# A change to a kernel

A Trainium2 kernel in raw Bass. Each change is traced through the code before it is run; then its result is given, and at the end why.

## The inputs

The reference program's inputs, by name, type and shape:

~~~text
x: float32 [8, 128, 128]
ctx_1024: float32 [8, 128, 128]
L0_attn_c_attn_w: float32 [384, 128]
L0_attn_c_attn_b: float32 [384]
L0_attn_q2l_w: float32 [32, 8]
L0_attn_q2l_b: float32 [32]
L0_attn_kv2l_w: float32 [32, 8]
L0_attn_kv2l_b: float32 [32]
L0_attn_l2o_w: float32 [8, 32]
L0_attn_l2o_b: float32 [8]
L0_attn_wqk_w: float32 [32, 32]
L0_attn_wqk_b: float32 [32]
L0_attn_cproj_w: float32 [128, 128]
L0_attn_cproj_b: float32 [128]
L0_xattn_wq_w: float32 [128, 128]
L0_xattn_wq_b: float32 [128]
L0_xattn_wk_w: float32 [128, 128]
L0_xattn_wk_b: float32 [128]
L0_xattn_wv_w: float32 [128, 128]
L0_xattn_wv_b: float32 [128]
L0_xattn_wo_w: float32 [128, 128]
L0_xattn_wo_b: float32 [128]
L0_ffn_Win: float32 [128, 64]
L0_ffn_bin_: float32 [64]
L0_ffn_W1: float32 [64, 16]
L0_ffn_b1: float32 [64, 16]
L0_ffn_W2: float32 [64, 16]
L0_ffn_b2: float32 [64]
L0_ffn_Wout: float32 [64, 128]
L0_ffn_bout: float32 [128]
L1_attn_pos_phases: float32 [2048, 128]
L1_attn_Wpv: float32 [128, 128]
L1_attn_bpv: float32 [128]
L1_attn_Wk: float32 [128, 128]
L1_attn_bk: float32 [128]
L1_attn_Wkv: float32 [128, 128]
L1_attn_bkv: float32 [128]
L1_attn_Wg1: float32 [256, 128]
L1_attn_bg1: float32 [128]
L1_attn_Wg2: float32 [128, 1]
L1_attn_bg2: float32 [1]
L1_attn_Wb1: float32 [128, 64]
L1_attn_bb1: float32 [64]
L1_attn_Wb2: float32 [64, 2]
L1_attn_bb2: float32 [2]
L1_attn_ln_g: float32 [128]
L1_attn_ln_b: float32 [128]
L1_attn_Wo: float32 [128, 128]
L1_attn_bo: float32 [128]
L1_xattn_wq: float32 [128, 128]
L1_xattn_bq: float32 [128]
L1_xattn_wk: float32 [128, 128]
L1_xattn_bk: float32 [128]
L1_xattn_wv: float32 [128, 128]
L1_xattn_bv: float32 [128]
L1_xattn_wo: float32 [128, 128]
L1_xattn_bo: float32 [128]
L1_ffn_W1: float32 [512, 128]
L1_ffn_b1: float32 [512]
L1_ffn_W2: float32 [128, 512]
L1_ffn_b2: float32 [128]
L2_attn_Wi: float32 [128, 128]
L2_attn_bi: float32 [128]
L2_attn_Wh: float32 [128, 128]
L2_attn_bh: float32 [128]
L2_xattn_WQ: float32 [128, 128]
L2_xattn_WK: float32 [128, 128]
L2_xattn_WV: float32 [128, 128]
L2_xattn_Wout: float32 [128, 128]
L2_xattn_p_param: float32 [128]
L2_xattn_shift: float32 [128]
L2_ffn_Wg: float32 [8, 128]
L2_ffn_W1: float32 [8, 512, 128]
L2_ffn_b1: float32 [8, 512]
L2_ffn_Wo: float32 [128, 256]
L2_ffn_bo: float32 [128]
L3_attn_Wq: float32 [128, 128]
L3_attn_Wk: float32 [128, 128]
L3_attn_Wv: float32 [128, 128]
L3_attn_Wo: float32 [128, 128]
L3_xattn_Wq: float32 [128, 128]
L3_xattn_bq: float32 [128]
L3_xattn_Wk: float32 [128, 128]
L3_xattn_bk: float32 [128]
L3_xattn_Wv: float32 [128, 128]
L3_xattn_bv: float32 [128]
L3_xattn_Wo: float32 [128, 128]
L3_xattn_bo: float32 [128]
L3_ffn_w_gate: float32 [512, 128]
L3_ffn_w_up: float32 [512, 128]
L3_ffn_w_down: float32 [128, 512]
~~~

## The kernel

This version passes the check below. Parts that the changes do not touch are left out, as marked.

~~~python
from contextlib import ExitStack
import numpy as np
import concourse.bass as bass
from concourse import mybir
ALU = mybir.AluOpType
ACT = mybir.ActivationFunctionType
AXIS_X = mybir.AxisListType.X
F32 = mybir.dt.float32
BF16 = mybir.dt.bfloat16
B, T, D = 8, 128, 128
H, HD = 16, 8
HH = H // 2
LAT, GROUPS = 32, 4
HB = B // 2
FF = 512
M, INNER = 64, 16
EXPERTS, EH = 8, 256
# ... lines 18 to 21 left out
KEY_PARTS = (0, 1, 0, 2, 0, 1)
TERMS, PARTS = 6, 3
# ... lines 24 to 56 left out
    def step(self, name):
        assert self.names[self.n] == name, (self.names[self.n], name)
        self.n += 1
        return 1
    def after(self, name):
        return self.base + self.names.index(name) + 1
def build(nc, packs, x_dram, ctx_dram, out_dram):
    with ExitStack() as ctx:
        def sb(name, shape, dt=F32):
            return ctx.enter_context(nc.sbuf_tensor(name, shape, dt))
        def sem(name):
            return ctx.enter_context(nc.semaphore(name))
        weights = {p: sb(f"weights_{p}", [128, WIDTH[p]]) for p in COLUMNS}
        where = {}
        for p, parts in COLUMNS.items():
            at = 0
# ... lines 73 to 75 left out
        def W(pack, name, start=0, width=None, rows=slice(0, 128)):
            at, w = where[pack, name]
# ... lines 78 to 86 left out
        moments = sb("moments", [128, B, 2])
        rstd = sb("rstd", [128, B])
        ln_eps = sb("ln_eps", [128, 1])
        ones = sb("ones", [128, 128])
# ... lines 91 to 96 stand in the diff
        weight_inverses = sb("weight_inverses", [128, 8])
        probsT = sb("probsT", [128, H, T])
        row_max = sb("row_max", [128, H])
        stack_max = sb("stack_max", [128, 2, H])
        row_rec = sb("row_rec", [128, H])
        row_rest = sb("row_rest", [128, H])
        peak_parts = sb("peak_parts", [128, PARTS * H], BF16)
        peaksT = sb("peaksT", [128, 2, T], BF16)
        mask16 = sb("mask16", [128, T], BF16)
        small = sb("small", [128, 24, 8])
        half_pi = sb("half_pi", [128, 1])
        minus_round = sb("minus_round", [128, 1])
        gelu_warm = sb("gelu_warm", [128, 1])
        ident16 = sb("ident16", [128, 128], BF16)
# ... lines 111 to 114 left out
        psum = ctx.enter_context(nc.psum_tensor("psum", [128, 8, 512], F32))
        ident = W("C", "identity")
        pe_done, act_done, vec_done, pool_done = (sem(x) for x in ("pe_done", "act_done", "vec_done", "pool_done"))
        P, A, V, G = Steps(), Steps(), Steps(), Steps()
        (qk_made, q_ready, k_ready, scores_made, half_shifted, half_exp, half_turned, half_copied, half_weighed,
         ctx_made, max_made, rec_made, biased_made) = (sem(x) for x in (
             "qk_made", "q_ready", "k_ready", "scores_made", "half_shifted", "half_exp", "half_turned", "half_copied",
             "half_weighed", "ctx_made", "max_made", "rec_made", "biased_made"))
        (half_made, half_max, part_made, peaks_split, peaks_turned, peaks_copied, turned_made, turned_biased,
         half_probs, half_kept, half_summed, sums_inverted, results_made, sums_taken, sums_turned, sums_scaled, keys_stacked) = (
            sem(x) for x in (
                "half_made", "half_max", "part_made", "peaks_split", "peaks_turned", "peaks_copied", "turned_made",
                "turned_biased", "half_probs", "half_kept", "half_summed", "sums_inverted", "results_made",
# ... lines 128 to 133 stand in the diff
        latent_taken, latent_turned = sem("latent_taken"), sem("latent_turned")
        stored, tables_cleared = sem("stored"), sem("tables_cleared")
        output = {"next": None, "here": None}
        def plan(pe=(), act=(), vec=(), pool=()):
            output["here"], output["next"] = output["next"], None
            if output["here"] is not None:
                gem, turned = output["here"]["gem"] is not None, output["here"]["turned"]
# ... lines 141 to 144 left out
        def bank(n, width=512, rows=128):
# ... lines 146 to 148 left out
        def by_batch(n, m=1):
            return psum[:, n:n + m, :].rearrange("p k (b c) -> p (k b) c", c=128)
# ... lines 151 to 160 left out
        def out_tensor(pe):
            if output["here"] is None:
                return
            gem, turned = output["here"]["gem"] is not None, output["here"]["turned"]
# ... lines 165 to 179 left out
        def out_scalar(act):
            if output["here"] is None:
                return
            bias, gem, turned = output["here"]["bias"], output["here"]["gem"], output["here"]["turned"]
# ... lines 184 to 211 left out
        LN = dict(pe=["xT0", "xT1"], act=["root", "xnT0", "xnT1"], vec=["stats", "aggr", "rstd", "xn0", "xn1"])
        def ln_vector(vec, source, target, again=""):
# ... lines 214 to 259 left out
        def half(ap, h):
            return ap[:, HB * h:HB * h + HB]
# ... lines 262 to 279 left out
        TILE = 64
        stack_rows = TERMS * HD
        query_stack, own_stack = (flat_all(scratch[:, 4 * j:4 * j + 4]).bitcast(BF16).rearrange(
            "p (q b t) -> p q b t", q=HH, b=B) for j in range(2))
        query_parts, key_parts = (flat_all(scratch[:, 16:19]).bitcast(BF16)[
            :, PARTS * B * T * j:PARTS * B * T * (j + 1)].rearrange("p (m b t) -> p m b t", m=PARTS, b=B) for j in range(2))
        query_rest, key_rest = normed, S(19)
# ... lines 287 to 295 left out
        ahead_copies = [(m, term, t) for m in range(PARTS) for term in range(TERMS) if KEY_PARTS[term] == m for t in range(2)]
# ... lines 297 to 314 left out
        def rest_ahead(pool, pack):
            home = ahead[pack]
            pool.wait_ge(parts_ahead, ahead_count(pack, 0))
            pool.tensor_tensor(flat(home["full"]), flat(home["full"]), home["parts"][0], ALU.subtract).then_inc(
                pool_done, G.step("ahead_rest"))
        def low_ahead(pool, pack):
            home = ahead[pack]
            pool.wait_ge(parts_ahead, ahead_count(pack, 1))
            pool.tensor_tensor(home["parts"][2], flat(home["full"]), home["parts"][1], ALU.subtract).then_inc(parts_ahead, 1)
# ... lines 324 to 335 left out
        def stack_ahead(queue, pack, copies):
            for m, term, t in copies:
                queue.wait_ge(parts_ahead, ahead_count(pack, m))
                queue.dma_start(ahead[pack]["stack"][TILE * t + term:TILE * t + stack_rows:TERMS],
                                as_rows(ahead[pack]["parts"][m])[TILE * t:TILE * t + TILE]).then_inc(keys_ahead, 16)
        def stacked_attention(pack, q, k, scale, q_b=None, k_b=None, wv=None, vb=None, ob=None, values=values,
                              self_attention=False, mask=None, keep=None, bias=None, prepare=False):
            made = [] if wv is None else ["v0", "v1"]
            source = normedT if self_attention else contextT
            n = stages_so_far["all"]
            done = B * n
            done_biased, done_masked = B * stages_so_far["biased"], B * stages_so_far["masked"]
            stages_so_far["all"] += 1
            stages_so_far["biased"] += bias is not None
            stages_so_far["masked"] += mask is not None
            ctx_all = normed
# ... lines 352 to 357 stand in the diff
            sums, n_mats = small[:, 0], len(ternary_weights)
# ... lines 359 to 372 stand in the diff
                return act.copy(out, source) if bias is None else act.activation(out, source, ACT.Identity, bias=bias)
            def rest(vec, out, source, bias, high):
                return vec.scalar_tensor_tensor(out=out, in0=source, scalar=0.0 if bias is None else bias, in1=high,
                                                op0=ALU.add, op1=ALU.subtract)
# ... lines 377 to 436 stand in the diff
                        for h in range(2):
                            last = pe.matmul(bank(4 + h), k, half(source, h), start=True, stop=True)
# ... lines 439 to 444 left out
                    def products_ahead():
                        for h in range(2):
                            last = pe.matmul(bank(h), W("L3", "xk"), half(contextT, h), start=True, stop=True)
                        last.then_inc(pe_done, P.step("ahead_k"))
# ... lines 449 to 454 left out
                    def scores(b, h):
                        if b == 0 and h == 0:
                            if early:
# ... lines 458 to 463 stand in the diff
                                pe.wait_ge(vec_done, V.after("mask16"))
                            if bias is not None:
                                pe.wait_ge(pool_done, G.after("bias16"))
                        if b % HB == 0 and h == 0:
                            pe.wait_ge(queries_stacked[b // HB], 16 * 2 * TERMS * (n + 1))
                        if b:
                            pe.wait_ge(half_max, 2 * (done + b) + h - 1)
                        elif h == 1 and not early:
                            pe.wait_ge(vec_done, V.after("ahead_v1"))
                        elif h == 1 and output["here"] is not None:
                            pe.wait_ge(vec_done, V.after("added1"))
                        for t in range(2):
                            if mask is not None:
                                pe.matmul(by_batch(2 * h + t), ident16[:], over_batches(mask16[:], HB), start=True, stop=False)
                            if bias is not None:
                                at = (2 * h + t) * HB * T
                                pe.matmul(bank(2 * h + t), ident16[:], bias16[:, at:at + HB * T], start=True, stop=False)
                        alone = mask is None and bias is None
                        for i in range(HB):
                            for t in range(2):
                                last = pe.matmul(by_batch(2 * h + t)[:, i], tile_of(query_stack, t, HB * h + i, b),
                                                 tile_of(key_stack, t, HB * h + i, b), start=alone,
                                                 stop=alone or i == HB - 1)
                        last.then_inc(half_made, 1)
                    def turn_peaks(b):
# ... lines 489 to 501 stand in the diff
                            else:
                                pe.wait_ge(turned_biased, 2 * (done_biased + b) + h)
                        else:
# ... lines 505 to 522 stand in the diff
                            pe.wait_ge(half_probs, 2 * (done + b) + h + 1)
                        else:
                            pe.wait_ge(half_kept, 2 * (done_masked + b) + h + 1)
                        for t in range(2):
                            for i in range(HB):
                                last = pe.matmul(psum[LAT * i:LAT * i + 2 * (HD + 1), sums_bank(b), h * T:(h + 1) * T],
                                                 values[:, b, 2 * i + h if grouped else HB * h + i, (HD + 1) * t:(HD + 1) * (t + 2)],
                                                 probsT[:, HH * h + HB * t + i], start=t == 0, stop=t == 1)
# ... lines 531 to 537 stand in the diff
                            last = pe.transpose(by_batch(7)[:, h], small_sums[:, h], ident)
                        last.then_inc(sums_turned, 1)
# ... lines 540 to 549 left out
                    for h in range(2):
                        pe.wait_ge(act_done, A.after(f"xnT{h}"))
                        if prepare and h == 1:
                            pe.wait_ge(vec_done, V.after("wclip"))
# ... lines 554 to 559 left out
                        products_ahead()
                    for b in range(2):
# ... lines 562 to 579 stand in the diff
                    if not grouped:
# ... lines 581 to 596 stand in the diff
                        if bias is None:
                            act.wait_ge(turned_made, 2 * (done + b) + h + 1)
                        else:
                            act.wait_ge(turned_biased, 2 * (done_biased + b) + h + 1)
                        if b:
                            act.wait_ge(half_summed, 2 * (done + b) + h - 1)
                        heads = slice(HH * h, HH * h + HH)
                        act.activation(flat(probsT[:, heads]),
                                       banks(4, 2) if bias is None else flat(biased_scores[:, heads]),
                                       ACT.Exp, scale=scale if bias is None else 1.0).then_inc(half_probs, 1)
                    def take_sums(b):
                        act.wait_ge(half_summed, 2 * (done + b) + 2)
                        if b:
                            act.wait_ge(sums_turned, done_turned + b)
                        act.copy(flat(small_sums), bank(6, 2 * T)).then_inc(sums_taken, 1)
                    act.wait_ge(loaded["L0_rest" if pack == "L0" else pack], 16)
                    ln_root(act)
# ... lines 614 to 637 stand in the diff
                            act_done, A.step("mean"))
                        act.activation(p_abs, W("L0", "p"), ACT.Abs).then_inc(act_done, A.step("p_abs"))
                        act.wait_ge(vec_done, V.after("moved"))
                        act.activation(p_sign, p_moved, ACT.Sign).then_inc(act_done, A.step("p_sign"))
                    act.preload_act_table(ACT.Exp)
# ... lines 643 to 650 stand in the diff
                        if prepare and b == 2:
                            act.wait_ge(vec_done, V.after("vclip"))
# ... lines 653 to 657 left out
                    if not grouped:
                        take_sums(B - 1)
                @block.gpsimd
# ... lines 661 to 667 stand in the diff
                    if ob is not None:
                        add_bias(pool, ob)
                    if bias is not None:
                        pool.tensor_scalar(bias16, bias, 1.0 / scale, None, ALU.mult).then_inc(
                            pool_done, G.step("bias16"))
                    if not early:
                        pool.wait_ge(vec_done, V.after("ahead_k"))
                        high_ahead(pool, "L3")
                        rest_ahead(pool, "L3")
                        pool.wait_ge(pool_done, G.after("ahead_rest"))
                        pool.tensor_copy(ahead["L3"]["parts"][1], flat(ahead["L3"]["full"])).then_inc(parts_ahead, 1)
                        low_ahead(pool, "L3")
                    def split(b):
                        high, mid, low = (peak_parts[:].rearrange("p (t m q) -> p t m q", t=2, m=PARTS)[:, :, j]
                                          for j in range(PARTS))
                        whole, left = (x.rearrange("p (t q) -> p t q", t=2) for x in (stack_max[:, b % 2], row_rest[:]))
                        at = 3 * (done + b)
                        pool.wait_ge(half_max, 2 * (done + b) + 2)
                        if done + b:
                            pool.wait_ge(peaks_turned, done + b)
                        pool.tensor_copy(high, whole).then_inc(part_made, 1)
                        pool.wait_ge(part_made, at + 1)
                        pool.tensor_tensor(left, whole, high, ALU.subtract).then_inc(part_made, 1)
                        pool.wait_ge(part_made, at + 2)
                        pool.tensor_copy(mid, left).then_inc(part_made, 1)
                        pool.wait_ge(part_made, at + 3)
                        pool.tensor_tensor(low, left, mid, ALU.subtract).then_inc(peaks_split, 1)
                    for b in range(B):
# ... lines 696 to 704 stand in the diff
                            vec.tensor_copy(head_values(half(values, h)).rearrange("p b q t d -> p (b q) t d"),
                                            bank(2 + h).rearrange("p (c t d) -> p c t d", t=2, d=HD)).then_inc(
                                vec_done, V.step(f"v{h}"))
                    def take_ahead():
                        vec.wait_ge(pe_done, P.after("ahead_k"))
                        vec.tensor_scalar(ahead["L3"]["full"], by_batch(0, 2), W("L3", "xk_b"), None, ALU.add).then_inc(
# ... lines 711 to 720 left out
                    def largest(b, h):
                        vec.wait_ge(half_made, 2 * (done + b) + h + 1)
                        if done + b >= 2:
                            vec.wait_ge(peaks_split, done + b - 1)
                        out = stack_max[:, b % 2].rearrange("p (t q) -> p t q", t=2)[:, :, HB * h:HB * h + HB]
                        vec.tensor_reduce(out, psum[:, 2 * h:2 * h + 2, :].rearrange("p t (i k) -> p t i k", k=T), AXIS_X,
                                          ALU.max).then_inc(half_max, 1)
                    def bias_turned(b, h):
                        heads = slice(HH * h, HH * h + HH)
                        vec.wait_ge(turned_made, 2 * (done + b) + h + 1)
                        if b:
                            vec.wait_ge(half_probs, 2 * (done + b) + h - 1)
# ... lines 733 to 736 left out
                    def keep_allowed(b, h):
                        vec.wait_ge(half_probs, 2 * (done + b) + h + 1)
                        here = probsT[:, HH * h:HH * h + HH]
                        vec.tensor_tensor(here, here, over_batches(keep, HH), ALU.min).then_inc(half_kept, 1)
                    def normalise_grouped(b):
# ... lines 742 to 744 left out
                        vec.wait_ge(half_summed, 2 * (done + b) + 2)
                        vec.transpose(flat(small_sums), bank(sums_bank(b), 2 * T)).then_inc(sums_taken, 1)
                        vec.wait_ge(sums_taken, done + b + 1)
# ... lines 748 to 792 left out
                    def means(b):
# ... lines 794 to 806 left out
                        if b in (5, 6):
                            h = b - 5
                            vec.wait_ge(vec_done, V.after("peak"))
                            tt(half(mean_z, h), half(mean_z, h),
                               half(peaks, h).unsqueeze(2).broadcast_to([128, HB, T]),
                               ALU.subtract).then_inc(vec_done, V.step(f"less{h}"))
                    if prepare:
                        sum_weights()
# ... lines 815 to 830 stand in the diff
                    vec.memset(bank(6, 2 * T), 0.0).then_inc(vec_done, V.step("clear"))
                    if prepare:
                        weights_and_phases()
                    for b in range(2):
# ... lines 835 to 853 stand in the diff
                            means(b)
                    if mask is not None:
# ... lines 856 to 858 left out
        def latent_stage(scale, causal):
# ... lines 860 to 885 left out
            with nc.Block() as block:
# ... lines 887 to 899 left out
                def _(pool):
# ... lines 901 to 946 left out
                    values_ahead(pool, "L0", "ahead_v1")
                @block.vector
                def _(vec):
                    vec.memset(ln_eps[:], LN_EPS)
                    vec.memset(ones[:], 1.0)
                    vec.memset(minus_ones[:], -1.0)
                    vec.memset(half_pi[:], float(np.pi / 2))
                    vec.memset(minus_round[:], -ROUND)
                    vec.memset(normedT_padded[:, :, 0:1], 0.0)
                    ln_vector(vec, residual, normed)
                    vec.wait_ge(loaded["C"], 16)
                    vec.tensor_copy(ident16[:], ident)
# ... lines 959 to 970 left out
                    def shift(b, h):
# ... lines 972 to 986 left out
                        vec.tensor_tensor(source, source, peak, ALU.subtract).then_inc(half_shifted, 1)
                    def normalise(b):
# ... lines 989 to 995 left out
                        vec.tensor_tensor(
                            ctx_all[:, b].rearrange("p (q t d) -> p q t d", t=2, d=HD),
                            sums[:, :, 0:2 * HD + 2].rearrange("p q (t c) -> p q t c", t=2)[:, :, :, 0:HD],
                            recs.unsqueeze(3).broadcast_to([128, HH, 2, HD]), ALU.mult).then_inc(ctx_made, 1)
# ... lines 1000 to 1009 left out
                def _(pe):
                    def product(n, weight, h):
                        return pe.matmul(bank(n), weight, half(normedT, h), start=True, stop=True)
                    def rope(u):
# ... lines 1014 to 1026 left out
                        for g in (2 * j, 2 * j + 1):
                            rows = slice(LAT * g, LAT * g + LAT)
# ... lines 1029 to 1031 left out
                    def map_queries(m):
# ... lines 1033 to 1042 left out
                        part = turned_part("q", "lat", g // 2)
# ... lines 1044 to 1046 left out
                    def scores(b, h):
                        pe.wait_ge(k_ready, 2 * b + h + 1)
                        if h == 0:
                            pe.wait_ge(act_done, A.after("map3" if b < HB else "map7"))
                        if b:
                            pe.wait_ge(half_shifted, 2 * b + h - 1)
                        else:
                            pe.wait_ge(vec_done, V.after(unit_name(13 if h else 9)))
                        for g in range(2):
                            quad = 2 * h + g
                            last = pe.matmul(bank(quad), q_mapped[:, quad, b], k_heads[:, 4 * quad:4 * quad + 4],
                                             start=True, stop=True)
                        last.then_inc(scores_made, 1)
# ... lines 1060 to 1103 left out
                    def weigh(b, h):
                        pe.wait_ge(half_copied, 2 * b + h + 1)
                        if h == 0:
                            pe.wait_ge(act_done, A.after("v"))
                            if b:
                                pe.wait_ge(latent_taken, b)
                        for t in range(2):
                            for i in range(HB):
                                last = pe.matmul(psum[LAT * i:LAT * i + 2 * (HD + 1), 7, h * T:(h + 1) * T],
                                                 values[:, b, HB * h + i, (HD + 1) * t:(HD + 1) * (t + 2)],
                                                 probsT[:, HH * h + 2 * i + t], start=t == 0, stop=t == 1)
                        last.then_inc(half_weighed, 1)
# ... lines 1116 to 1175 left out
                def _(act):
# ... lines 1177 to 1189 left out
                    def copy(b, h):
                        act.wait_ge(half_turned, 2 * b + h + 1)
                        if b:
                            act.wait_ge(half_weighed, 2 * b + h - 1)
                        act.copy(flat(probsT[:, HH * h:HH * h + HH]), banks(4, 2)).then_inc(half_copied, 1)
# ... lines 1195 to 1199 left out
                    def take_ahead(j):
                        act.wait_ge(pe_done, P.after(aheads[j]))
                        if j < 2:
                            high = act.activation(home["parts"][0][:, HB * T * j:HB * T * (j + 1)], bank(6), ACT.Identity,
# ... lines 1204 to 1350 left out
                 vec=[*LN["vec"], "const", "carry", "cv", "cm", "sv", "k0", "angle", "sm", "pc", "ps", "p", *ternary_steps("L1"),
                      "g", "gmax", "vg", "wc", "wm", "diff", "ws", "wn", "ks", "k", "bp", "bk", "b",
                      *[x + "2" for x in LN["vec"]], "r0", "r1"],
# ... lines 1354 to 1531 left out
        def quantised_ffn(pack, gated):
# ... lines 1533 to 1565 left out
            with nc.Block() as block:
                @block.vector
                def _(vec):
# ... lines 1569 to 1581 left out
                    def quantise(p):
                        pair = slice(2 * p, 2 * p + 2)
# ... lines 1584 to 1644 left out
                def _(pe):
# ... lines 1646 to 1668 left out
                    for b in range(B):
# ... lines 1670 to 1675 left out
                        turned = bank(turns[b % 2], 256).bitcast(BF16).rearrange("p (c k) -> p c k", k=T)
# ... lines 1677 to 1683 left out
                def _(act):
# ... lines 1685 to 1706 left out
                    def copy(b):
                        act.wait_ge(pe_done, P.after(f"hT{b}"))
                        act.copy(hqT[:, b], bank(turns[b % 2], 256).bitcast(BF16)).then_inc(act_done, A.step(f"T{b}"))
# ... lines 1710 to 1752 left out
                 vec=[*LN["vec"], *ternary_steps("L3"), "r"], pool=["ahead_rest"])
# ... lines 1754 to 1781 left out
                    def step(t):
                        pe.wait_ge(state_made, t)
                        for j in range(4):
                            last = pe.matmul(banks(2, 2)[32 * j:32 * j + 32, t * B:(t + 1) * B],
                                             W("L2", "wh", 32 * j, 32), states[:, t - 1], start=False, stop=True,
                                             skip_group_check=True)
                        last.then_inc(sum_made, 1)
# ... lines 1789 to 1817 left out
                    def step(t):
                        if t:
                            act.wait_ge(sum_made, t)
                        act.activation(states[:, t], banks(2, 2)[:, t * B:(t + 1) * B],
                                       ACT.Tanh).then_inc(state_made, 1)
# ... lines 1823 to 1828 left out
        def experts_ffn():
            rows = PARTS * EXPERTS
# ... lines 1831 to 1837 left out
            part = [S(9 + j)[:, 0:HB] for j in range(3)]
# ... lines 1839 to 1855 left out
            with nc.Block() as block:
                @block.vector
                def _(vec):
# ... lines 1859 to 1889 left out
                    chain(vec.tensor_copy(parts[:, :, 0], weight), "high")
                    chain(tt(weight, weight, parts[:, :, 0], ALU.subtract), "rest")
                    chain(vec.tensor_copy(parts[:, :, 1], weight), "mid")
                    tt(parts[:, :, 2], weight, parts[:, :, 1], ALU.subtract).then_inc(vec_done, V.step("low"))
                    tt(denom, denom, rec, ALU.mult).then_inc(vec_done, V.step("share"))
                    for u, (e, h, c) in enumerate(order):
                        pair = 2 * (u % 3)
# ... lines 1897 to 1931 left out
                def _(pe):
# ... lines 1933 to 1940 left out
                    def hidden(u):
# ... lines 1942 to 1944 left out
                        for j in range(2):
                            at = e * 2 * EH + j * EH + c * 128
# ... lines 1947 to 2013 left out
def _columns(v, rows=128):
# ... lines 2015 to 2032 left out
def _pad(a, rows=128):
    return np.concatenate([a, np.zeros((rows - a.shape[0], a.shape[1]), a.dtype)])
def lay_out(i):
# ... lines 2036 to 2048 left out
    per = INNER // 2
    def hinges(a):
        return a.reshape(M, 2, per).transpose(1, 0, 2).reshape(2 * M, per)
    rows, cols = pos[:, None], pos[None, :]
# ... lines 2053 to 2108 left out
    L3 = {
# ... lines 2110 to 2139 left out
~~~

## The check

Each version is built for the chip and then run in the instruction-level simulator with its race detector on. The run must end, and the outputs must be finite and agree with the reference within bounds. A version can fail by a data race, a semaphore race, a deadlock, NaN or inf, wrong values, a read of memory that it has not written, or a refusal by the build. The simulator fills memory that was never written with NaN and refuses most reads of bytes that still belong to an earlier tile.

## Change 1, to the kernel above

~~~diff
--- before.py
+++ after.py
@@ -91,6 +91,7 @@
         values = sb("values", [128, B, HH, 3 * (HD + 1)])
         mean_values = sb("mean_values", [128, B, HH, 3 * (HD + 1)])
         minus_ones = sb("minus_ones", [PARTS * 32, 2 * T], BF16)
+        peak_rows = sb("peak_rows", [PARTS * H, H], BF16)
         position_waves = sb("position_waves", [128, 2, T])
         ternary = {"L1": sb("ternary_L1", [128, 2, FF], BF16), "L3": sb("ternary_L3", [128, 3, FF], BF16)}
         weight_scales = sb("weight_scales", [128, 8])
@@ -128,6 +129,7 @@
                 "sums_taken", "sums_turned", "sums_scaled", "keys_stacked"))
         queries_stacked = [sem(f"queries_stacked{h}") for h in range(2)]
         peaks_placed = [sem(f"peaks_placed{j}") for j in range(2)]
+        keys_stacked_second = sem("keys_stacked_second")
         keys_ahead, parts_ahead, weights_summed = sem("keys_ahead"), sem("parts_ahead"), sem("weights_summed")
         state_made, sum_made = sem("state_made"), sem("sum_made")
         loaded = {name: sem(f"loaded_{name}") for name in ("C", "x", "ctx", "L0", "L0_rest", "L1", "L2", "L3")}
@@ -352,6 +354,9 @@
             early = not self_attention
             key_stack = own_stack if self_attention else ahead[pack]["stack"]
             grouped = mask is None and bias is None
+            direct = 3
+            def placed(b):
+                return 32 * (len(range(direct + (direct + b) % 2, B, 2)) * n + (b - direct) // 2 + 1)
             done_grouped = B * stages_so_far["grouped"]
             done_turned = done - done_grouped
             stages_so_far["grouped"] += grouped
@@ -359,14 +364,15 @@
             c1, c2 = 6.28125, float(2 * np.pi - 6.28125)
             plan(pe=[*(["wsum", "mean"] if prepare else []), *LN["pe"], "q0", "q1"] if early else
                  [*LN["pe"], "q0", "q1", "k", *made, "ahead_k", "ahead_v0", "ahead_v1"],
-                 act=([*LN["act"], "qhigh0", "qhigh1", "qmid0", "qmid1",
+                 act=([*LN["act"], "qhigh0",
                       *(["mean", "p_abs", "p_sign", "ln", "exp"] if prepare else [])] if early else
-                      [*LN["act"], "qhigh0", "qhigh1", "qmid0", "qmid1", "khigh", "kmid"]),
-                 vec=([*LN["vec"], *(["wclip", "wrec"] if prepare else []), "qrest0", "qrest1", "qlow0", "qlow1", "clear",
+                      [*LN["act"], "qhigh0", "khigh"]),
+                 vec=([*LN["vec"], *(["wclip", "wrec", "rows0", "rows1", "rows2", "rows3"] if prepare else []),
+                      "qrest0", "qmid0", "qlow0", "qhigh1", "qrest1", "qmid1", "qlow1", "clear",
                       *(["moved", "p0", "p1", "p2", "p3", "p4", "pclip", "p", "pinv", "vclip",
                          "z", "peak", "less0", "less1"] if prepare else [])] if early else
-                      [*LN["vec"], "qrest0", "qrest1", "qlow0", "qlow1", "krest", "mask16", *made, "ahead_k", "ahead_v0",
-                       "ahead_v1", "clear"]),
+                      [*LN["vec"], "qrest0", "qmid0", "qlow0", "krest", "kmid", "qhigh1", "qrest1", "qmid1", "qlow1",
+                       "mask16", *made, "ahead_k", "ahead_v0", "ahead_v1", "clear"]),
                  pool=[*([] if early else ["klow"]), *(["bias"] if ob is not None else []),
                        *(["bias16"] if bias is not None else []), *([] if early else ["ahead_rest"])])
             def part(act, out, source, bias):
@@ -377,60 +383,60 @@
             def sums_bank(b):
                 return 6 + b % 2 if grouped else 6
             def peaks_bank(b):
-                return 7 - b % 2 if grouped else 7
+                return 6 + b % 2 if grouped and b != 2 else 7
             def tile_of(stack, t, p, b, rows=stack_rows):
                 return stack[TILE * t:TILE * t + rows, p, b]
-            def stack_keys_of(queue, m, t):
-                if m == 2:
+            def stack_keys_of(queue, m, h, t):
+                if m == 0:
+                    queue.wait_ge(act_done, A.after("khigh"))
+                elif m == 1:
+                    queue.wait_ge(vec_done, V.after("kmid"))
+                else:
                     queue.wait_ge(pool_done, G.after("klow"))
-                else:
-                    queue.wait_ge(act_done, A.after(("khigh", "kmid")[m]))
                 for term in range(TERMS):
                     if KEY_PARTS[term] == m:
                         rows = slice(TILE * t + term, TILE * t + stack_rows, TERMS)
-                        queue.dma_start(key_stack[rows], key_parts[TILE * t:TILE * t + TILE, m]).then_inc(
-                            keys_stacked, 16)
+                        queue.dma_start(key_stack[rows, :, HB * h:HB * h + HB],
+                                        half(key_parts[TILE * t:TILE * t + TILE, m], h)).then_inc(
+                            keys_stacked_second if h else keys_stacked, 16)
             def stack_queries_of(queue, m, h, t):
-                if m == 2:
-                    queue.wait_ge(vec_done, V.after(f"qlow{h}"))
+                if m == 0 and h == 0:
+                    queue.wait_ge(act_done, A.after("qhigh0"))
                 else:
-                    queue.wait_ge(act_done, A.after((f"qhigh{h}", f"qmid{h}")[m]))
+                    queue.wait_ge(vec_done, V.after(f"{('qhigh', 'qmid', 'qlow')[m]}{h}"))
                 for term in range(TERMS):
                     if QUERY_PARTS[term] == m:
                         rows = slice(TILE * t + term, TILE * t + stack_rows, TERMS)
                         queue.dma_start(query_stack[rows, :, HB * h:HB * h + HB],
                                         half(query_parts[TILE * t:TILE * t + TILE, m], h)).then_inc(
                             queries_stacked[h], 16)
+            def stack_copies(queue, t):
+                for h in range(2):
+                    for m in range(PARTS):
+                        stack_queries_of(queue, m, h, t)
+                        if not early:
+                            stack_keys_of(queue, m, h, t)
             with nc.Block() as block:
                 @block.sync
                 def _(sync):
-                    def stack_keys(m):
-                        stack_keys_of(sync, m, 0)
-                    def stack_queries(m, h):
-                        stack_queries_of(sync, m, h, 0)
                     if not early:
                         for t in range(2):
                             first = TILE * t + stack_rows
                             sync.dma_start(key_stack[first:first + PARTS].rearrange("m q (c b) t -> m (q c) (b t)", b=2),
                                            minus_ones[:]).then_inc(keys_stacked, 16)
-                    for m in range(PARTS):
-                        stack_queries(m, 0)
-                    if not early:
-                        for m in range(PARTS):
-                            stack_keys(m)
-                    for m in range(PARTS):
-                        stack_queries(m, 1)
+                    stack_copies(sync, 0)
                     if not early:
                         ones_ahead(sync, "L3")
-                    for b in range(B):
+                    for b in range(direct, B):
                         sync.wait_ge(peaks_copied, done + b + 1)
                         for t in range(2):
                             first = TILE * t + stack_rows
                             sync.dma_start(query_stack[first:first + PARTS, :, b],
                                            peaksT[PARTS * HH * t:PARTS * HH * (t + 1), b % 2]).then_inc(
                                 peaks_placed[b % 2], 16)
-                        if not early and 2 <= b:
-                            stack_ahead(sync, "L3", ahead_copies[2 * b - 4:2 * b - 2])
+                        if not early:
+                            at = 12 * (b - direct) // (B - direct)
+                            stack_ahead(sync, "L3", ahead_copies[at:12 * (b + 1 - direct) // (B - direct)])
                 @block.tensor
                 def _(pe):
                     def k_product():
@@ -458,6 +464,10 @@
                                 pe.wait_ge(keys_ahead, 16 * (2 * TERMS + 2) * (ahead[pack]["n"] + 1))
                             else:
                                 pe.wait_ge(keys_stacked, 16 * (2 * TERMS + 2))
+                        if b == HB and h == 0 and not early:
+                            pe.wait_ge(keys_stacked_second, 16 * 2 * TERMS)
+                        if b == 0 and h == 0:
+                            if not early:
                                 pe.wait_ge(vec_done, V.after("ahead_k"))
                             pe.wait_ge(act_done, A.after("xnT1"))
                             if mask is not None:
@@ -489,13 +499,15 @@
                         pe.wait_ge(peaks_split, done + b + 1)
                         if b:
                             pe.wait_ge(peaks_copied, done + b)
-                        if b >= 3:
-                            pe.wait_ge(sums_taken if grouped else results_made, done + b - 2)
+                        if b >= 4:
+                            pe.wait_ge(sums_taken if grouped else results_made, done + b - 3)
                         pe.matmul(psum[0:PARTS * H, peaks_bank(b), 2 * T:3 * T], peak_parts[:], ident16[:], start=True,
                                   stop=True).then_inc(peaks_turned, 1)
                     def turned(b, h):
-                        if h == 0:
-                            pe.wait_ge(peaks_placed[b % 2], 32 * ((done + b) // 2 + 1))
+                        if h == 0 and b < direct:
+                            pe.wait_ge(peaks_copied, done + b + 1)
+                        elif h == 0:
+                            pe.wait_ge(peaks_placed[b % 2], placed(b))
                         if b or h:
                             if bias is None:
                                 pe.wait_ge(half_probs, 2 * (done + b) + h)
@@ -505,18 +517,24 @@
                             pe.wait_ge(vec_done, V.after("clear"))
                             if prepare:
                                 pe.wait_ge(act_done, A.after("mean"))
+                        rows = stack_rows if b < direct else stack_rows + PARTS
                         for i in range(HB):
                             for t in range(2):
                                 last = pe.matmul(by_batch(4 + t)[:, i],
-                                                 tile_of(key_stack, t, HB * h + i, b, stack_rows + PARTS),
-                                                 tile_of(query_stack, t, HB * h + i, b, stack_rows + PARTS),
-                                                 start=True, stop=True)
+                                                 tile_of(key_stack, t, HB * h + i, b, rows),
+                                                 tile_of(query_stack, t, HB * h + i, b, rows),
+                                                 start=True, stop=b >= direct)
+                                if b < direct:
+                                    head = HH * t + HB * h + i
+                                    last = pe.matmul(by_batch(4 + t)[:, i],
+                                                     peak_rows[:, head:head + 1].broadcast_to([PARTS * H, T]),
+                                                     peaksT[0:PARTS * H, b % 2], start=False, stop=True)
                         last.then_inc(turned_made, 1)
                     def weigh(b, h):
                         if h == 0 and grouped:
                             if b >= 2:
                                 pe.wait_ge(sums_taken, done + b - 1)
-                            pe.wait_ge(peaks_copied, done + min(b + 2, B))
+                            pe.wait_ge(peaks_copied, done + min(b + 3 if b else 2, B))
                         elif h == 0 and b:
                             pe.wait_ge(sums_taken, done + b)
                         if mask is None:
@@ -531,7 +549,7 @@
                         last.then_inc(half_summed, 1)
                     def turn_sums(b):
                         pe.wait_ge(sums_taken, done + b + 1)
-                        pe.wait_ge(peaks_copied, done + min(b + 3, B))
+                        pe.wait_ge(peaks_copied, done + min(b + 4, B))
                         if b:
                             pe.wait_ge(results_made, done + b)
                         for h in range(2):
@@ -562,18 +580,27 @@
                         scores(b, 0)
                         scores(b, 1)
                     turn_peaks(0)
-                    for b in range(B):
+                    turned(0, 0)
+                    scores(2, 0)
+                    turn_peaks(1)
+                    turned(0, 1)
+                    scores(2, 1)
+                    weigh(0, 0)
+                    scores(3, 0)
+                    scores(3, 1)
+                    for b in range(1, B):
                         turned(b, 0)
-                        if b + 1 < B:
-                            turn_peaks(b + 1)
+                        if b == 1:
+                            turn_peaks(2)
+                        if b + 3 < B:
+                            scores(b + 3, 0)
+                        weigh(b - 1, 1)
                         if b + 2 < B:
-                            scores(b + 2, 0)
-                        if b:
-                            weigh(b - 1, 1)
+                            turn_peaks(b + 2)
                         turned(b, 1)
-                        if b + 2 < B:
-                            scores(b + 2, 1)
-                        if b and not grouped:
+                        if b + 3 < B:
+                            scores(b + 3, 1)
+                        if not grouped:
                             turn_sums(b - 1)
                         weigh(b, 0)
                     weigh(B - 1, 1)
@@ -581,16 +608,12 @@
                         turn_sums(B - 1)
                 @block.scalar
                 def _(act):
-                    def high_keys():
-                        act.wait_ge(pe_done, P.after("k"))
-                        part(act, key_parts[:, 0], by_batch(4, 2), k_b).then_inc(act_done, A.step("khigh"))
-                    def mid_keys():
-                        act.wait_ge(vec_done, V.after("krest"))
-                        act.copy(key_parts[:, 1], key_rest).then_inc(act_done, A.step("kmid"))
                     def take_peaks(b):
                         act.wait_ge(peaks_turned, done + b + 1)
-                        if done + b >= 2:
-                            act.wait_ge(peaks_placed[b % 2], 32 * ((done + b) // 2))
+                        if b >= direct + 2:
+                            act.wait_ge(peaks_placed[b % 2], placed(b - 2))
+                        elif b >= 2:
+                            act.wait_ge(turned_made, 2 * (done + b) - 2)
                         act.copy(peaksT[0:PARTS * H, b % 2], psum[0:PARTS * H, peaks_bank(b), 2 * T:3 * T]).then_inc(
                             peaks_copied, 1)
                     def exponential(b, h):
@@ -614,24 +637,12 @@
                     if early:
                         act.wait_ge(keys_ahead, 16 * (2 * TERMS + 2) * (ahead[pack]["n"] + 1))
                     ln_scalar(act)
-                    for h in range(2):
-                        act.wait_ge(pe_done, P.after(f"q{h}"))
-                        part(act, half(query_parts[:, 0], h), by_batch(6 + h), q_b).then_inc(
-                            act_done, A.step(f"qhigh{h}"))
-                    for h in range(2):
-                        act.wait_ge(vec_done, V.after(f"qrest{h}"))
-                        act.copy(half(query_parts[:, 1], h), half(query_rest, h)).then_inc(
-                            act_done, A.step(f"qmid{h}"))
-                    for m in range(PARTS):
-                        stack_queries_of(act, m, 0, 1)
+                    act.wait_ge(pe_done, P.after("q0"))
+                    part(act, half(query_parts[:, 0], 0), by_batch(6), q_b).then_inc(act_done, A.step("qhigh0"))
                     if not early:
-                        high_keys()
-                        stack_keys_of(act, 0, 1)
-                        mid_keys()
-                        stack_keys_of(act, 1, 1)
-                        stack_keys_of(act, 2, 1)
-                    for m in range(PARTS):
-                        stack_queries_of(act, m, 1, 1)
+                        act.wait_ge(pe_done, P.after("k"))
+                        part(act, key_parts[:, 0], by_batch(4, 2), k_b).then_inc(act_done, A.step("khigh"))
+                    stack_copies(act, 1)
                     if prepare:
                         act.wait_ge(pe_done, P.after("mean"))
                         act.activation(mean_v, by_batch(4, 2), ACT.Abs, bias=W("L0", "shift")).then_inc(
@@ -643,8 +654,10 @@
                     take_peaks(0)
                     for b in range(B):
                         exponential(b, 0)
-                        if b + 1 < B:
+                        if b < 2:
                             take_peaks(b + 1)
+                        if b and b + 2 < B:
+                            take_peaks(b + 2)
                         if b and not grouped:
                             take_sums(b - 1)
                         exponential(b, 1)
@@ -661,7 +674,7 @@
                 def _(pool):
                     if not early:
                         pool.wait_ge(vec_done, V.after("krest"))
-                        pool.wait_ge(act_done, A.after("kmid"))
+                        pool.wait_ge(vec_done, V.after("kmid"))
                         pool.tensor_tensor(key_parts[:, 2], key_rest, key_parts[:, 1], ALU.subtract).then_inc(
                             pool_done, G.step("klow"))
                     pool.wait_ge(loaded["L0_rest" if pack == "L0" else pack], 16)
@@ -696,9 +709,38 @@
                         split(b)
                 @block.vector
                 def _(vec):
-                    def key_rest_step():
+                    def key_parts_steps():
                         vec.wait_ge(act_done, A.after("khigh"))
                         rest(vec, key_rest, by_batch(4, 2), k_b, key_parts[:, 0]).then_inc(vec_done, V.step("krest"))
+                        vec.wait_ge(vec_done, V.after("krest"))
+                        vec.tensor_copy(key_parts[:, 1], key_rest).then_inc(vec_done, V.step("kmid"))
+                    def query_parts_steps(h):
+                        high, mid, low = (half(query_parts[:, m], h) for m in range(PARTS))
+                        left = half(query_rest, h)
+                        if h:
+                            vec.wait_ge(pe_done, P.after("q1"))
+                            if q_b is None:
+                                ins = vec.tensor_copy(high, by_batch(6 + h))
+                            else:
+                                ins = vec.tensor_scalar(high, by_batch(6 + h), q_b, None, ALU.add)
+                            ins.then_inc(vec_done, V.step("qhigh1"))
+                            vec.wait_ge(vec_done, V.after("qhigh1"))
+                        else:
+                            vec.wait_ge(act_done, A.after("qhigh0"))
+                        rest(vec, left, by_batch(6 + h), q_b, high).then_inc(vec_done, V.step(f"qrest{h}"))
+                        vec.wait_ge(vec_done, V.after(f"qrest{h}"))
+                        vec.tensor_copy(mid, left).then_inc(vec_done, V.step(f"qmid{h}"))
+                        vec.wait_ge(vec_done, V.after(f"qmid{h}"))
+                        vec.tensor_tensor(low, left, mid, ALU.subtract).then_inc(vec_done, V.step(f"qlow{h}"))
+                    def peak_rows_steps():
+                        for t in range(2):
+                            rows = peak_rows[:, HH * t:HH * t + HH]
+                            one, two, three = (ident16[0:PARTS * H, HH * (PARTS * t + m):HH * (PARTS * t + m + 1)]
+                                               for m in range(PARTS))
+                            vec.scalar_tensor_tensor(out=rows, in0=one, scalar=-1.0, in1=two, op0=ALU.mult,
+                                                     op1=ALU.subtract).then_inc(vec_done, V.step(f"rows{2 * t}"))
+                            vec.wait_ge(vec_done, V.after(f"rows{2 * t}"))
+                            vec.tensor_tensor(rows, rows, three, ALU.subtract).then_inc(vec_done, V.step(f"rows{2 * t + 1}"))
                     def take_values():
                         for h in range(len(made)):
                             vec.wait_ge(pe_done, P.after(f"v{h}"))
@@ -815,16 +857,12 @@
                     ln_vector(vec, residual, normed)
                     if prepare:
                         scale_weights()
-                    for h in range(2):
-                        vec.wait_ge(act_done, A.after(f"qhigh{h}"))
-                        rest(vec, half(query_rest, h), by_batch(6 + h), q_b, half(query_parts[:, 0], h)).then_inc(
-                            vec_done, V.step(f"qrest{h}"))
-                    for h in range(2):
-                        vec.wait_ge(act_done, A.after(f"qmid{h}"))
-                        vec.tensor_tensor(half(query_parts[:, 2], h), half(query_rest, h), half(query_parts[:, 1], h),
-                                          ALU.subtract).then_inc(vec_done, V.step(f"qlow{h}"))
+                        peak_rows_steps()
+                    query_parts_steps(0)
                     if not early:
-                        key_rest_step()
+                        key_parts_steps()
+                    query_parts_steps(1)
+                    if not early:
                         vec.tensor_copy(mask16[:], mask).then_inc(vec_done, V.step("mask16"))
                         take_values()
                         take_ahead()
@@ -835,19 +873,25 @@
                         largest(b, 0)
                         largest(b, 1)
                     for b in range(B):
-                        more = b + 2 < B
+                        more = b + 3 < B
                         if bias is not None:
                             bias_turned(b, 0)
+                        if b == 0:
+                            largest(2, 0)
                         if mask is not None and b:
                             keep_allowed(b - 1, 1)
-                        if more:
-                            largest(b + 2, 0)
+                        if b and more:
+                            largest(b + 3, 0)
                         if mask is not None:
                             keep_allowed(b, 0)
                         if bias is not None:
                             bias_turned(b, 1)
-                        if more:
-                            largest(b + 2, 1)
+                        if b == 0:
+                            largest(2, 1)
+                            largest(3, 0)
+                            largest(3, 1)
+                        elif more:
+                            largest(b + 3, 1)
                         if b:
                             (normalise_grouped if grouped else normalise)(b - 1)
                         if prepare:
~~~

### Trace

1. Hunks, in order.
- `peak_rows` [48, 16] BF16 is new, 32 bytes per partition; semaphore `keys_stacked_second` is new.
- `direct = 3` and `placed(b)` are new. The plan drops act steps `qhigh1/qmid0/qmid1/kmid` and adds vec steps `rows0..3`, `qmid*`, `qhigh1`, `kmid`.
- `peaks_bank` becomes 6 + b%2 when grouped, with b=2 in bank 7. Key copies split by batch half. `stack_copies` serves sync and act.
- Sync places peaks only for b=3..7 and re-slices `ahead_copies`.
- PE: the key wait is split, the `turn_peaks` wait moves to b-3, `turned` gains a direct path, and `weigh`/`turn_sums` waits and the loop order change.
- Act: `take_peaks` waits and positions. Pool: `klow` waits on vec. Vec: query/key splits, `peak_rows_steps`, `largest` one batch further ahead.

2. Step names. Early vec code runs LN, `scale_weights`, rows0..3, then qrest0/qmid0/qlow0, qhigh1/qrest1/qmid1/qlow1, clear. This is the plan's order. The non-early stage inserts krest, kmid after qlow0 and mask16 after qlow1, again as planned. Act performs qhigh0, then khigh. Pool's `klow` waits `V.after("kmid")`, which exists. No assertion is met.

3. Does the direct product give the right value? `peak_parts` is laid out (t m q), so row k = 24t + 8m + q. `ident16[0:48, 8*(3t+m):...]` has its one at that k. Vec forms -one - two, then subtracts three, so column 8t+q holds -1 at the three parts of that head. `head = HH * t + HB * h + i` matches the q index 4h+i used by `largest`. lhsT is [48,128] broadcast over keys and rhs is `peaksT[0:48, b%2]` over queries, giving minus the query's peak on every key. The old rows gave the same sum. All 16 columns are written, so no NaN enters.

4. Is the accumulation sound? Score product `start=True`, then the peak product with `start=False` follows at once on the same columns. The Trainium skill's PSUM page says the first clears the bank's bits and sets those of its columns, and the next adds. The next i starts only after this group is finished. Operands are bf16 in SBUF from partition 0, K=48, output 128 fp32 columns within one bank. Legal.

5. Who writes `peak_rows` before a read? The writer is under `prepare`, whose code reads L0 weights. Call lines are left out; mean and ternary preparation for L1 place it at L0, which comes first. `turned(0,0)` waits `V.after("clear")`, later than rows3 in vec. `ident16` is written in the earlier latent block. rows1 and rows3 each wait for their in-place predecessor.

6. `placed`: odd b has range(3,8,2), three per stage; b=3,5,7 give 32, 64, 96 plus 96n. Even b has range(4,8,2), two per stage; b=4,6 give 32, 64 plus 64n. Sync issues exactly two DMAs of 16 per b. Can DMAs of b=3 and b=5 fill each other's count? The b=5 pair needs `peaks_copied` 6, and `take_peaks(5)` first waits `placed(3)`. Likewise `take_peaks(6)` waits `placed(4)`. The semaphores stay unambiguous. Across stages, `turned(6)` and `turned(7)` have consumed the last counts.

7. `peaksT` reuse: `take_peaks(2)` waits turned_made 2 (turned 0 complete), b=3 waits 4 (turned 1), b=4 waits 6 (turned 2). Those are precisely the direct readers.

8. Keys: first half has 6 terms × 2 tiles plus 2 ones = 14 DMAs, matching `16 * (2 * TERMS + 2)`. The second half has 12 on its own semaphore, waited before `scores(4,0)`. `scores(0..3)` and `turned(0..3)` read batches 0..3 only, and the later ones follow that wait on PE. `ahead_copies` slices are 0-2, 2-4, 4-7, 7-9, 9-12: all twelve.

9. Grouped banks 6 and 7. turn_peaks(0) uses bank 6. Vec's `clear` memset also touches bank 6, and PE has not yet waited for `clear`: a collision? `turn_peaks(0)` waits peaks_split, hence half_max 2, raised by `largest(0,1)`, queued on vec after `clear`. VectorE is strict FIFO and the pipe drains between operations; the columns are also disjoint (0:256 against 256:384). The q0 readers of bank 6 finished earlier through qmid0 and the stacked queries. Ordered.
 weigh(0,0) in bank 6 waits peaks_copied 2. turn_peaks(2) and (3) use bank 7, each after the preceding copy. weigh(1,0) in bank 7 waits peaks_copied 4. turn_peaks(4) in bank 6 waits sums_taken 1, so vec has left batch 0. weigh(2,0) waits 5. Middle: turn_peaks(6), bank 6, waits sums_taken 3, covering batch 2. Last: turn_peaks(7) waits 4, covering batch 3 in bank 7; weigh(5,0) waits copied 8.

10. Ungrouped, bank 7: turn_peaks(4) in trip 2 waits results_made 1, after turn_sums(0) of trip 1. turn_sums(0) waits copied 4, and turn_peaks(3) is already issued. In general turn_peaks(b+2) waits results b-2, the last turn_sums issued. Closed by `results_made, done + b - 3`.

11. Deadlock, opening: scores(2,0) needs half_max 3 from the prelude. turn_peaks(1) needs split(1), which needs half_max 4 and peaks_turned 1. weigh(0,0) needs exp(0,0) (or keep_allowed(0,0), placed before `largest(2,1)` in vec) and, grouped, take_peaks(1), which act runs after exp(0,0). scores(3,0) needs half_max 5 from `largest(2,0)`; `largest(3,*)` needs split(1), available.
 Trip 1: exp(1,0) needs turned(1,0) and weigh(0,0). take_peaks(2) needs turn_peaks(2). take_peaks(3) needs turn_peaks(3) and turned_made 4. Is there a cycle with turned(1,1)? Its own waits need half_probs 3, raised by exp(1,0) before those copies, or turned_biased 3 from vec; of the copies, turn_peaks(3) ahead of it on PE needs take_peaks(2) but not take_peaks(3). No cycle. take_sums(0) needs weigh(0,1), issued before turn_peaks(3).

12. Trip 2: weigh(1,1) with the mask needs keep_allowed(1,1), which vec reaches after normalise(0). normalise(0) needs turn_sums(0), from trip 1. `largest(4,1)` needs scores(4,1), also trip 1. turn_peaks(4) waits split(4), fed by it. take_peaks(4) waits turned(2,1), which follows turn_peaks(4) and needs exp(2,0), already run. From trip 3, take_peaks(5) waits for turn_peaks(5) and sync's DMA. In trip 5 scores stop at batch 7, vec's `more` uses the same bound b+3, and turn_peaks(7) is there. Trips 6 and 7 add none. The counts balance.

13. Query splitting: vec alone reads bank 7 for h=1 after `P.after("q1")`; `qrest0` reads bank 6 after qhigh0. The high/mid/low chain waits on each step. The vec copies into BF16 SBUF are legal, and scores wait for all twelve half copies. Later PE products in the left-out lines cannot be checked for banks; `scores(0,1)` waiting `ahead_v1` points to banks 2 and 3.

14. Weighing: no fault remains. The riskiest access is the peak transposes sharing banks 6 and 7 with the sums, closed by `peaks_copied, done + min(b + 3 if b else 2, B)` and the sums_taken wait at b-3. Residual doubt lies in left-out bank users and the prepare call's position. The forecast is a pass.

Verdict before the run: it passes the check (chance of passing: 82 in 100).

### Result

The version failed with a data race.

~~~text
PsumBankConflict: PSUM bank conflict (core 0): PE WRITE(psum) and the earlier PE WRITE(psum) both use PSUM bank 5, partitions 0-31, and nothing orders them: the earlier instruction is PE instruction #463 and engine PE is only synchronized with PE instructions through #460. PSUM collision: two Tensor Engine matmuls from different row tiles (stationary operands at SBUF partitions 64 and 0, tiling mode 64x128) write the same PSUM bank quadrant (partitions 0-127 and 0-127) without ordering. The PE array runs different row tiles of one tiling mode concurrently; on trn2 this is NRT error 1004 (PSUM_COLLISION) at 4 or more fp32 columns per matmul and silently wrong sums at 1-2 columns.
Prior Instruction I-1309 :  PE Matmult out=[dt.float32@psum_set+2560:[[4096, 128], [1, 128]]] in=[dt.bfloat16@scratch_set+2621440:[[40960, 48], [1, 128]], dt.bfloat16@scratch_set+2641920:[[40960, 48], [1, 128]]] start_tensor_calc=True stop_tensor_calc=False tile_size=(64, 128) tile_position=(64, 0) 
Current Instruction I-1310 :  PE Matmult out=[dt.float32@psum_set+2560:[[4096, 128], [1, 128]]] in=[dt.bfloat16@peaksT_set:[[256, 48], [1, 128]], dt.bfloat16@peak_rows_set+8:[[16, 48], [0, 128]]] start_tensor_calc=False stop_tensor_calc=True tile_size=(64, 128) tile_position=(0, 0) 
~~~

## Trying a fix

The message names two Tensor Engine writes to bank 5: instruction #463 (I-1309), a score product with its stationary operand in `scratch` at partition 64 and tile_position=(64, 0), and I-1310, the peak product from `peak_rows` with tile_position=(0, 0). Both are 64x128 tiles. In `turned`, `tile_of(..., t, ...)` starts at `TILE * t`, so t = 1 is row tile 64, while the added `peak_rows` product always has 48 rows from partition 0. It follows at once into the same columns of `by_batch(5)`, and different row tiles of one mode run concurrently. For t = 0 both use row tile 0. The repair can remove the tile pair within the mode. Widening the peak product to 128 rows does this without a second copy of the peaks at partition 64. `scores` already pairs a 128-row mask product with the same 48-row tiles. Rows 48 to 127 must be zero in `peak_rows` and finite in `peaksT`, in both slots.

~~~diff
--- before.py
+++ after.py
@@ -92,5 +92,5 @@
         mean_values = sb("mean_values", [128, B, HH, 3 * (HD + 1)])
         minus_ones = sb("minus_ones", [PARTS * 32, 2 * T], BF16)
-        peak_rows = sb("peak_rows", [PARTS * H, H], BF16)
+        peak_rows = sb("peak_rows", [128, H], BF16)
         position_waves = sb("position_waves", [128, 2, T])
         ternary = {"L1": sb("ternary_L1", [128, 2, FF], BF16), "L3": sb("ternary_L3", [128, 3, FF], BF16)}
@@ -528,6 +528,6 @@
                                     head = HH * t + HB * h + i
                                     last = pe.matmul(by_batch(4 + t)[:, i],
-                                                     peak_rows[:, head:head + 1].broadcast_to([PARTS * H, T]),
-                                                     peaksT[0:PARTS * H, b % 2], start=False, stop=True)
+                                                     peak_rows[:, head:head + 1].broadcast_to([128, T]),
+                                                     peaksT[:, b % 2], start=False, stop=True)
                         last.then_inc(turned_made, 1)
                     def weigh(b, h):
@@ -734,7 +734,8 @@
                         vec.tensor_tensor(low, left, mid, ALU.subtract).then_inc(vec_done, V.step(f"qlow{h}"))
                     def peak_rows_steps():
+                        vec.memset(peaksT[:], 0.0)
                         for t in range(2):
                             rows = peak_rows[:, HH * t:HH * t + HH]
-                            one, two, three = (ident16[0:PARTS * H, HH * (PARTS * t + m):HH * (PARTS * t + m + 1)]
+                            one, two, three = (ident16[:, HH * (PARTS * t + m):HH * (PARTS * t + m + 1)]
                                                for m in range(PARTS))
                             vec.scalar_tensor_tensor(out=rows, in0=one, scalar=-1.0, in1=two, op0=ALU.mult,
~~~

The peak product now spans all rows, so bank 5 no longer sees two row tiles of one mode. Identity columns 0 to 47 are zero below row 47, so the added rows contribute nothing. The memset precedes the `largest` calls whose counts lead to `take_peaks`, and precedes `clear`. The main risk is the order from a 48-row product to a 128-row one; `scores` shows only the reverse directly. Left-out uses of `peaksT` and later faults remain possible. Chance of passing: 82 in 100.

The patched version passed the check.

The run bears out the row-tile cause, and the new order, from a 48-row product to a 128-row one in one bank, passed. The patched version was not run on a chip. The patch cures the fault and keeps the direct path. Its memset runs only under `prepare`, so it rests on left-out lines that rows 48 to 127 of `peaksT` stay finite until the later stages read them. No printed line shows another place to mend.

## Why change 1 failed

The rule, from the Trainium skill's PSUM page: two TensorE writes from different row tiles of one tiling mode must not reach one bank × quadrant at the same time, and software has to keep them apart. Nothing beyond issue order put the t = 1 score product of the next i after the previous peak product in bank 5 either, though the message does not report that pair. Before the change the peak rode in extra rows of the score product, so there was no second write. A chip would be harmed too: that page measured error 1004 at four or more fp32 columns, and these write 128.

The trace in hindsight. Step 4 went wrong. It wrote "Operands are bf16 in SBUF from partition 0, K=48" and "the next adds" as if issue order were enough. That is true only for t = 0. Its sentence "The next i starts only after this group is finished" fails for the same reason: in bank 5 the next score product and the previous peak product were in different row tiles. Writing out `return stack[TILE * t:TILE * t + rows, p, b]` for t = 1, beside `peaksT[0:PARTS * H, b % 2]`, shows the two start partitions. The patched version keeps the peak operands at partition 0 but spans all 128 rows, so the two products are no longer row tiles of one mode.

Step 9 also leaned on a false support: disjoint columns of bank 6 give no protection, since the PSUM page measured collisions at disjoint columns of one bank. What closes that place is the wait chain through `half_max` and `peaks_split`, together with `clear` standing ahead of `largest(0, 1)` in vec's queue. Step 14 then ranked the shared banks 6 and 7 as the riskiest access and passed over the new accumulation.

To carry over. When a change adds a matmul with fewer than 128 rows that writes a bank which another such matmul writes, accumulating or not, write out the start partition of both stationary operands for every tile index. Different row tiles of one tiling mode writing one bank × quadrant need ordering beyond PE issue order.
